# A change to a kernel

A Trainium2 kernel in raw Bass. Each change is traced through the code before it is run; then its result is given, and at the end why.

## The inputs

From the reference program:

~~~python
kernel_name = 'mk_adj_ffn_d1_adj_256_90e4c5'
~~~

The reference program's inputs, by name, type and shape:

~~~text
x: float32 [4096, 256]
adj: float32 [4096, 4096]
L0_gnn_W: float32 [256, 256]
L0_gnn_a: float32 [512]
L0_ffn_Wr: float32 [256, 8]
L0_ffn_br: float32 [8]
L0_ffn_ln_g: float32 [8, 256]
L0_ffn_ln_b: float32 [8, 256]
L0_ffn_W1: float32 [8, 256, 1024]
L0_ffn_b1: float32 [8, 1024]
L0_ffn_W2: float32 [8, 1024, 256]
L0_ffn_b2: float32 [8, 256]
~~~

## The kernel

This version passes the check below. Parts that the changes do not touch are left out, as marked.

~~~python
from contextlib import ExitStack
import concourse.bass as bass
from concourse import mybir
ALU = mybir.AluOpType
ACT = mybir.ActivationFunctionType
F32 = mybir.dt.float32
F16 = mybir.dt.float16
BF16 = mybir.dt.bfloat16
U32 = mybir.dt.uint32
I32 = mybir.dt.int32
P = 128
SLOPE = 0.2
LN_EPS = 1e-5
MASKED = 1.0e15
LOSCALE = 1024.0
PSCALE = 1024.0
def build(nc, x, adj, gnn_w, gnn_a, w_r, b_r, ln_g, ln_b, w1, b1, w2, b2, out):
    N, D = x.shape
    E = w_r.shape[1]
    HID = w1.shape[2]
    T = N // P
    KD = D // P
    HC = HID // P
    G = 4
    GJ = T // G
    GW = GJ * P
    HALF = N // 2
    S = 2
    R = S * P
    REGION = N + R
# ... lines 31 to 36 stand in the diff
    wsplit_dram = nc.dram_tensor("wsplit_dram", [E * CHUNKS, P, 2 * CW], F16, kind="Internal").ap()
    y_dram = nc.dram_tensor("y_dram", [2 * N + FT * R, D], F32, kind="Internal").ap()
    adj_tiles = adj.rearrange("(t p) n -> t p n", p=P)
    x_view = x.rearrange("(t p) d -> p t d", p=P)
    out_view = out.rearrange("(t p) d -> p t d", p=P)
    w1_view = w1.rearrange("e (k p) h -> e k p h", p=P)
    w2_view = w2.rearrange("e (q c p) d -> e q p c d", q=2, p=P)
    y_view = y_dram[0:2 * N, :].rearrange("(t p k) d -> p t (k d)", p=P, k=2)
    with ExitStack() as ctx:
        def sb(name, shape, dt, stack=ctx):
            return stack.enter_context(nc.sbuf_tensor(name, shape, dt))
        def sem(name):
            return ctx.enter_context(nc.semaphore(name))
        def row_like(buffer, start, width):
            return buffer[:, start:start + width]
        tp = [ctx.enter_context(nc.psum_tensor(f"tp{u}", [P, GW], F32)) for u in range(2)]
        acc = [ctx.enter_context(nc.psum_tensor(f"acc{u}", [P, 2 * D], F32)) for u in range(2)]
        xt_ps = ctx.enter_context(nc.psum_tensor("xt_ps", [P, 512], F32))
        rt_ps = ctx.enter_context(nc.psum_tensor("rt_ps", [P, 512], F32))
        x_all = sb("x_all", [P, T, D], F32)
        ident = sb("ident", [P, P], F32)
        top_all = sb("top_all", [P, T, 2], F32)
        gate = sb("gate", [P, 2, T], F32)
        count = sb("count", [P, E], F32)
        table_e = sb("table_e", [1, FT], I32)
        table_row = sb("table_row", [1, FT], I32)
        tail_row = sb("tail_row", [1, E], I32)
        g_cols = sb("g_cols", [P, E, KD], F32)
        b_cols = sb("b_cols", [P, E, KD], F32)
        b1_cols = sb("b1_cols", [P, E, HC], F32)
        front = ExitStack()
        adj_sb = sb("adj_sb", [P, N], F32, front)
        bias_sb = sb("bias_sb", [P, N], BF16, front)
# ... lines 70 to 72 left out
        wh = sb("wh", [P, T, 2, D], F16, front)
# ... lines 74 to 81 left out
        w_r_sb = sb("w_r_sb", [P, KD, E], F32, front)
        b_r_rep = sb("b_r_rep", [P, E], F32, front)
        s_col8 = sb("s_col8", [P, T], F32, front)
        half_neg = sb("half_neg", [P, T], F32, front)
        big = sb("big", [P, 1], F32, front)
# ... lines 87 to 112 left out
        wcat = row_like(sc[1], 0, KD * (D + 2)).rearrange("p (k n) -> p k n", k=KD)
        a_rep = row_like(sc[1], 1024, 2 * D).rearrange("p (k n) -> p k n", k=2)
        wa_rep = row_like(sc[1], 1536, KD * P).rearrange("p (k n) -> p k n", k=KD)
        bst = row_like(sc[1], 2048, T * 6).rearrange("p (t n) -> p t n", t=T)
        mean, var, rstd, s_col, gap = (row_like(sc[1], 2560 + T * k, T) for k in range(5))
        wjunk = row_like(sc[1], 3072, D)
        zrow = sb("zrow", [P, S * ROW], F32, front)
        tb = sb("tb", [1, 3 * E * FT], F32, front)
        iota_t = sb("iota_t", [1, FT], F32, front)
        small = sb("small", [P, 5 * E], F32, front)
        front.close()
        ffn_stack = ExitStack()
# ... lines 125 to 131 stand in the diff
        x_down = sb("x_down", [P, KD * R], F16, ffn_stack)
        hf = sb("hf", [P, HC * R], F32, ffn_stack)
        h_hi = [sb(f"h_hi{u}", [P, HC * R], F16, ffn_stack) for u in range(2)]
        h_lo = [sb(f"h_lo{u}", [P, HC * R], F16, ffn_stack) for u in range(2)]
        y_sb = sb("y_sb", [P, S, D], F32, ffn_stack)
        dump = sb("dump", [P, S], F32, ffn_stack)
# ... lines 138 to 144 stand in the diff
        s_wp = sem("w_chunk_rest_done")
        s_ve1 = sem("ln1_var_eps_done")
        s_ve2 = sem("ln2_var_eps_done")
        s_du = sem("dump_rows_done")
        s_dz = sem("dump_choice_done")
        s_x = [sem(f"x_loaded{c}") for c in range(4)]
        s_par = sem("params_loaded")
        s_pc = sem("pool_consts")
        s_ps = sem("pool_step")
        s_ds = sem("dve_step")
        s_apart = sem("carries_a_register_wait")
        s_st = sem("ln_stats_done")
        s_var = sem("ln_var_done")
        s_rstd = sem("rstd_done")
# ... lines 159 to 161 left out
        s_wa = sem("wa_done")
# ... lines 163 to 167 left out
        s_adj = [sem(f"adj_half_loaded{h}") for h in range(2)]
        s_mk = [sem(f"mask_half_done{h}") for h in range(2)]
# ... lines 170 to 173 left out
        s_b = [sem(f"masked_half_done{h}") for h in range(2)]
# ... lines 175 to 202 left out
        s_tail = sem("tails_zeroed")
        s_d = sem("gate_gap_done")
        s_ge = sem("gate_exp_done")
# ... lines 206 to 212 stand in the diff
        s_xh = sem("ffn_x_split")
        s_g1 = sem("ffn_hidden_half_in_psum")
        s_ge1 = sem("ffn_gelu_half_done")
        s_hc = sem("ffn_h_hi_done")
        s_hh = sem("ffn_hidden_split")
        s_g2 = sem("ffn_y_in_psum")
        s_yc = sem("ffn_y_low_added")
# ... lines 220 to 226 stand in the diff
        block = ctx.enter_context(nc.Block())
        def chain(eng, sem_, base):
            n = [0]
            def link(ins):
                n[0] += 1
                ins.then_inc(sem_, 1)
                eng.wait_ge(sem_, base + n[0])
            return link, n
        def apart(eng):
            eng.sem_inc(s_apart, 1)
# ... lines 237 to 263 stand in the diff
                src = w1_view[e, q] if q < 2 else w2_view[e, q - 2]
                dst = wf[q % 2][:, :]
                if q >= 2:
                    dst = dst.rearrange("p (c d) -> p c d", d=D)
                sp.dma_start(dst, src).then_inc(s_wf[q % 2], 16)
            def store_w(e, q):
                sp.wait_ge(s_wsp, CHUNKS * e + q + 1)
                sp.dma_start(wsplit_dram[CHUNKS * e + q], wsp[q % 2][:, :]).then_inc(s_wst[q % 2], 16)
            load_adj(0, 0)
            load_adj(0, 1)
            with nc.allow_non_contiguous_dma(reason="one column for each partition"):
# ... lines 275 to 280 stand in the diff
                    for h in range(2):
                        if not (last and q == CHUNKS - 1):
                            sp.wait_ge(s_mk[h], i + 1)
                            load_adj(i + 1, h)
                    if not (first and q < 2):
                        sp.wait_ge(s_wsp, i - 1)
# ... lines 287 to 292 left out
            with sp.Fori(1, E - 1) as e:
                tile_step(e)
            tile_step(E - 1, last=True)
            store_w(E - 1, CHUNKS - 1)
            for u in range(2):
                sp.wait_ge(s_wst[u], 16 * E * CHUNKS // 2)
            def load_expert(e):
                sp.dma_start(w_sb[:, e * CHUNKS * 2 * CW:(e + 1) * CHUNKS * 2 * CW].rearrange("p (q n) -> p q n", q=CHUNKS),
                             wsplit_dram[e * CHUNKS:(e + 1) * CHUNKS].rearrange("q p n -> p q n")).then_inc(s_wl[e], 16)
            for h in range(2):
                sp.wait_ge(s_mk[h], T)
            load_expert(0)
            sp.wait_ge(s_m, T)
            sp.wait_ge(s_c, T)
            sp.wait_ge(s_relu, T)
# ... lines 308 to 315 stand in the diff
            for u in range(2):
                sp.wait_ge(s_sc[u], 32 * TO)
            sp.wait_ge(s_av, G * T)
            sp.wait_ge(s_slot, T)
# ... lines 320 to 348 stand in the diff
            pool.memset(tri[:, :], 1.0).then_inc(s_ps, 1)
            pool.memset(half_neg[:, :], -0.5).then_inc(s_ps, 1)
            pool.memset(ones[:, :], 1.0).then_inc(s_ps, 1)
            pool.memset(zrow[:, :], 0.0).then_inc(s_ps, 1)
            pool.wait_ge(s_ps, 5)
            pool.affine_select(out=ident[:, :], in_=ident[:, :], compare_op=ALU.not_equal, fill=1.0, base=0,
                               pattern=[[-1, P]], channel_multiplier=1).then_inc(s_pc, 1)
            pool.affine_select(out=tri[:, :], in_=tri[:, :], compare_op=ALU.is_gt, fill=0.0, base=0,
                               pattern=[[1, P]], channel_multiplier=-1).then_inc(s_pc, 1)
            pool.affine_select(out=off_diag[:, :], in_=ones[:, :], compare_op=ALU.not_equal, fill=0.0, base=0,
                               pattern=[[-1, P]], channel_multiplier=1).then_inc(s_pc, 1)
            pool.iota(iota_e[:, :], [[1, E]], base=0, channel_multiplier=0,
                      allow_small_or_imprecise_dtypes=True).then_inc(s_pc, 1)
            pool.iota(count[:, :], [[REGION, E]], base=0, channel_multiplier=0,
                      allow_small_or_imprecise_dtypes=True).then_inc(s_pc, 1)
            pool.iota(iota_t[:, :], [[1, FT]], base=0, channel_multiplier=0,
# ... lines 365 to 374 stand in the diff
            def cast_w(e, q):
                if not (isinstance(e, int) and e == 0 and q < 2):
                    pool.wait_ge(s_wst[q % 2], 16 * (2 * e + q // 2))
                    apart(pool)
                src = w1_view[e, q] if q < 2 else w2_view[e, q - 2]
                dst = wsp[q % 2][:, 0:CW]
                if q >= 2:
                    dst = dst.rearrange("p (c d) -> p c d", d=D)
                pool.dma_start(dst, src).then_inc(s_wc[q % 2], 16)
            def split_w(e, q):
# ... lines 385 to 388 left out
                pool.tensor_tensor(wf[u][:, :], wf[u][:, :], wsp[u][:, 0:CW], ALU.subtract).then_inc(s_wp, 1)
                pool.wait_ge(s_wp, i + 1)
                apart(pool)
                pool.tensor_scalar(wsp[u][:, CW:2 * CW], wf[u][:, :], LOSCALE, 0.0, ALU.mult, ALU.add).then_inc(s_wsp, 1)
            def rstd1(n):
                pool.wait_ge(s_mv1, n + 1)
                apart(pool)
                pool.tensor_scalar(rs1[:, 0:1], mv1[:, 1:2], 1.0, LN_EPS, ALU.mult, ALU.add).then_inc(s_ve1, 1)
                pool.wait_ge(s_ve1, n + 1)
                pool.tensor_tensor(rs1[:, 1:2], rs1[:, 0:1], half_neg[:, 0:1], ALU.pow).then_inc(s_r1, 1)
            def rstd2(n):
                pool.wait_ge(s_mv2, n + 1)
                apart(pool)
                pool.tensor_scalar(rs2[:, 0:1], mv2[:, 1:2], 1.0, LN_EPS, ALU.mult, ALU.add).then_inc(s_ve2, 1)
                pool.wait_ge(s_ve2, n + 1)
                pool.tensor_tensor(rs2[:, 1:2], rs2[:, 0:1], half_neg[:, 0:1], ALU.pow).then_inc(s_r2, 1)
            def copy_row(n, u):
# ... lines 406 to 408 left out
                pool.tensor_copy(row_a[u][:, D:ROW], dest[:, bass.ds(n, 1), 0]).then_inc(s_rows, 1)
                pool.tensor_copy(row_b[u][:, D:ROW], dest[:, bass.ds(n, 1), 1]).then_inc(s_rows, 1)
            def scatter_rows(n, u):
# ... lines 412 to 414 left out
                for k, rows in enumerate((row_a, row_b)):
                    pool.indirect_dma_start(
                        out=rows_dram[:, :], out_offset=bass.IndirectOffsetOnAxis(ap=slot[u][:, k:k + 1], axis=0),
                        in_=rows[u][:, :], in_offset=None).then_inc(s_sc[u], 16)
# ... lines 419 to 439 left out
            with pool.Fori(1, E - 1) as e:
# ... lines 441 to 444 left out
            for u in range(2):
                pool.wait_ge(s_sc[u], 32 * TO)
            pool.wait_ge(s_av, G * T)
# ... lines 448 to 461 stand in the diff
                if within(t, 2, FT):
# ... lines 463 to 469 stand in the diff
                apart(pool)
                for s in range(S):
                    pool.indirect_dma_start(
# ... lines 473 to 486 stand in the diff
        def _(pe):
            pe.wait_ge(s_pc, 7)
            def project_t(i, u):
# ... lines 490 to 492 left out
                for k in range(KD):
                    m = pe.transpose(tp[u][:, k * P:(k + 1) * P], xn[u][:, k * P:(k + 1) * P], ident[:, :])
                m.then_inc(s_xnt_ps, 1)
            def project(i, u):
# ... lines 497 to 500 left out
                for k in range(KD):
                    pe.matmul(tp[u][:, 512:512 + D + 2], xnt[u][:, k * P:(k + 1) * P], wcat[:, k, :],
                              start=(k == 0), stop=(k == KD - 1))
                for k in range(KD):
                    m = pe.matmul(acc[u][:, 0:P], wa_rep[:, k, :], xnt[u][:, k * P:(k + 1) * P],
                                  start=(k == 0), stop=(k == KD - 1))
                m.then_inc(s_wh, 1)
            pe.wait_ge(s_wa, 1)
            def first_step(i, u):
# ... lines 510 to 513 left out
            steps(pe, first_step)
            def p_transpose(i, u, g):
# ... lines 516 to 519 left out
                for c in range(GJ):
                    m = pe.transpose(tp[g % 2][:, c * P:(c + 1) * P], sc[u][:, (GJ * g + c) * P:(GJ * g + c + 1) * P], ident[:, :])
# ... lines 522 to 533 left out
            def router_t(i):
                pe.wait_ge(s_xl, i + 1)
                for k in range(KD):
                    m = pe.transpose(xt_ps[:, k * P:(k + 1) * P], xn[0][:, k * P:(k + 1) * P], ident[:, :])
                m.then_inc(s_xlp, 1)
            def router_mm(i):
# ... lines 540 to 542 left out
                for k in range(KD):
                    m = pe.matmul(rt_ps[:, 0:E], xnt[0][:, k * P:(k + 1) * P], w_r_sb[:, k, :], start=(k == 0), stop=(k == KD - 1))
# ... lines 545 to 549 left out
            def attend(i, u):
# ... lines 551 to 565 left out
                if within(i, 2, T + 1):
                    router_pos(i - 2)
                if within(i, 1, T):
# ... lines 569 to 581 stand in the diff
            def up(t):
                e = expert_of(t)
                pe.wait_ge(s_wr, e + 1)
                pe.wait_ge(s_xh, t + 1)
                for c in range(HC):
                    if c % (HC // 2) == 0 and within(t, 1, FT):
                        pe.wait_ge(s_ge1, 2 * t - 1 + c // (HC // 2))
                    o = tp[c // 4][:, (c % 4) * R:(c % 4 + 1) * R]
                    for k in range(KD):
                        at = e * (CHUNKS * 2 * CW) + k * 2 * CW + c * P
                        w_hi = w_sb[:, bass.ds(at, P)]
                        w_lo = w_sb[:, bass.ds(at + CW, P)]
                        cols = slice(k * R, (k + 1) * R)
                        pe.matmul(o, w_hi, x_hi[:, cols], start=(k == 0), stop=False)
                        pe.matmul(o, w_hi, x_lo[:, cols], start=False, stop=False)
                        m = pe.matmul(o, w_lo, x_down[:, cols], start=False, stop=(k == KD - 1))
                    if c % (HC // 2) == HC // 2 - 1:
                        m.then_inc(s_g1, 1)
            def down(t, u):
                e = expert_of(t)
                pe.wait_ge(s_hh, t + 1)
                if within(t, 1, FT):
                    pe.wait_ge(s_y, t)
                for c in range(HC):
                    w_both = w_blocks[:, bass.ds(e * CHUNKS + 2 + c // 4, 1), :, (c % 4) * D:(c % 4 + 1) * D].rearrange("p a z n -> p (a z) n")
                    w_hi = w_both[:, 0, :]
                    for s in range(S):
                        pe.matmul(acc[s][:, :], h_hi[u][:, c * R + s * P:c * R + (s + 1) * P], w_both,
                                  start=(c == 0), stop=False, skip_group_check=True)
                    for s in range(S):
                        m = pe.matmul(acc[s][:, 0:D], h_lo[u][:, c * R + s * P:c * R + (s + 1) * P], w_hi,
                                      start=False, stop=(c == HC - 1), skip_group_check=True)
                m.then_inc(s_g2, 1)
# ... lines 615 to 641 stand in the diff
                    if within(i, 2, T):
                        act.wait_ge(s_wh, i - 1)
                    act.activation(xnt[u][:, :], tp[u][:, 0:D], ACT.Copy).then_inc(s_xnt, 1)
                if within(i, 1, T):
                    n, v = i - 1, 1 - u
                    act.wait_ge(s_wh, n + 1)
# ... lines 648 to 660 stand in the diff
                act.activation(sc[u][:, 0:HALF], t_row[:, 0:HALF], ACT.Relu, bias=s_col8[:, bass.ds(n, 1)],
                               scale=1.0 - SLOPE).then_inc(s_relu, 1)
            def exps(n, u, h):
                if h == 0:
                    act.wait_ge(s_m, n + 1)
                cols = slice(h * HALF, (h + 1) * HALF)
                act.activation(sc[u][:, cols], sc[u][:, cols], ACT.Exp, bias=neg_m[u][:, 0:1], scale=1.0,
                               accum_out=rsum[u][:, h:h + 1]).then_inc(s_e[h], 1)
            def p_hi(i, g):
# ... lines 670 to 672 left out
                act.activation(pt_hi[g][:, :], tp[g % 2][:, :], ACT.Copy, scale=PSCALE).then_inc(s_hi, 1)
            def router(n):
                act.wait_ge(s_xlp, n + 1)
                act.activation(xnt[0][:, :], xt_ps[:, 0:D], ACT.Copy).then_inc(s_xlt, 1)
            def attend(i, u):
# ... lines 678 to 682 left out
                if within(i, 0, T - 3):
                    mask(i + 2, 0)
# ... lines 685 to 692 left out
                if within(i, 0, T - 3):
                    mask(i + 2, 1)
                if now:
                    p_hi(i, 3)
                if within(i, 0, T - 2):
                    exps(i + 1, 1 - u, 1)
# ... lines 699 to 719 stand in the diff
                e = expert_of(t)
                act.wait_ge(s_xtp, t + 1)
                if within(t, 1, FT):
                    act.wait_ge(s_xh, t)
                for k in range(KD):
                    ins = act.activation(xg[:, k * R:(k + 1) * R], xt_ps[:, k * R:(k + 1) * R], ACT.Identity,
                                         bias=b_cols[:, bass.ds(e, 1), k], scale=g_cols[:, bass.ds(e, 1), k])
                ins.then_inc(s_xg, 1)
            def gelu(t):
                e = expert_of(t)
                for c in range(HC):
                    if c % (HC // 2) == 0:
                        act.wait_ge(s_g1, 2 * t + 1 + c // (HC // 2))
                        if c == 0 and within(t, 1, FT):
                            act.wait_ge(s_hh, t)
                    ins = act.activation(hf[:, c * R:(c + 1) * R], tp[c // 4][:, (c % 4) * R:(c % 4 + 1) * R], ACT.Gelu,
                                         bias=b1_cols[:, bass.ds(e, 1), c])
                    if c % (HC // 2) == HC // 2 - 1:
                        ins.then_inc(s_ge1, 1)
            act.wait_ge(s_tab, 1)
            for u in range(2):
# ... lines 741 to 778 stand in the diff
                    link(dve.tensor_tensor_reduce(wjunk, wcat[:, k, 0:D], a_rep[:, h, :], 1.0, 0.0,
# ... lines 780 to 803 stand in the diff
            dve.wait_ge(s_s8, 1)
            dve.wait_ge(s_wh, T)
            dve.sem_inc(s_s8, 1)
            dve.wait_ge(s_tr, 2 * T)
            def scores(n, u):
                if within(n, 2, T):
                    dve.wait_ge(s_t, G * (n - 1))
                dve.scalar_tensor_tensor(out=sc[u][:, HALF:N], in0=t_row[:, HALF:N], scalar=s_col8[:, bass.ds(n, 1)],
                                         in1=t2_row[:, HALF:N], op0=ALU.add, op1=ALU.max).then_inc(s_c, 1)
            def masked(n, u, h):
                if h == 0:
                    for k in range(2):
                        dve.wait_ge(s_mk[k], n + 1)
                    diag = bias_sb[:, bass.ds(n * P, P)]
                    dve.tensor_tensor(diag, diag, off_diag[:, :], ALU.mult).then_inc(s_dg, 1)
# ... lines 819 to 822 left out
                cols = slice(h * HALF, (h + 1) * HALF)
                dve.tensor_tensor_reduce(sc[u][:, cols], sc[u][:, cols], bias_sb[:, cols], 1.0, -3.0e38,
                                         ALU.subtract, ALU.max, mx[:, h:h + 1]).then_inc(s_b[h], 1)
                if h == 1:
                    for k in range(2):
                        dve.wait_ge(s_b[k], n + 1)
                    dve.tensor_scalar(neg_m[u][:, :], mx[:, 0:1], mx[:, 1:2], -1.0, ALU.max, ALU.mult).then_inc(s_m, 1)
            def p_lo(i, g):
                dve.wait_ge(s_hi, G * i + g + 1)
                dve.scalar_tensor_tensor(out=pt_lo[g][:, :], in0=tp[g % 2][:, :], scalar=PSCALE, in1=pt_hi[g][:, :],
                                         op0=ALU.mult, op1=ALU.subtract).then_inc(s_lo, 1)
            LINKS = {1: 5, 2: 1, 4: 5, 5: 2}
            def post(i, u, stage):
                link, n = chain(dve, s_post[stage], i * LINKS.get(stage, 0))
                xi = tile_of(i)
                if stage == 1:
                    dve.wait_ge(s_av, G * i + G)
                    dve.wait_ge(s_e[1], i + 1)
                    link(dve.tensor_scalar(rinv[:, 0:1], rsum[u][:, 0:1], rsum[u][:, 1:2], PSCALE, ALU.add, ALU.mult))
                    link(dve.reciprocal(rinv[:, 1:2], rinv[:, 0:1]))
                    link(dve.scalar_tensor_tensor(out=xi, in0=acc[u][:, 0:D], scalar=rinv[:, 1:2], in1=xi, op0=ALU.mult, op1=ALU.add))
                    link(dve.scalar_tensor_tensor(out=xi, in0=acc[u][:, D:2 * D], scalar=rinv[:, 1:2], in1=xi, op0=ALU.mult,
                                                  op1=ALU.add))
# ... lines 846 to 851 left out
                if stage == 2:
# ... lines 853 to 855 left out
                    dve.tensor_scalar(xn[0][:, :], xi, mv1[:, 0:1], rs1[:, 1:2], ALU.subtract, ALU.mult).then_inc(s_xl, 1)
# ... lines 857 to 861 left out
                if stage == 3:
# ... lines 863 to 866 left out
                    dve.tensor_scalar(row_a[u][:, 0:D], xn[0][:, :], mv2[:, 0:1], rs2[:, 1:2], ALU.subtract,
                                      ALU.mult).then_inc(s_row, 1)
                if stage == 4:
# ... lines 870 to 875 left out
                    dve.tensor_copy(top_all[:, bass.ds(i, 1), :].rearrange("p a d -> p (a d)"), top8[:, 0:2]).then_inc(s_top, 1)
# ... lines 877 to 879 left out
                    dve.tensor_tensor(oh[:, :], oh1[:, :], oh2[:, :], ALU.add).then_inc(s_oh, 1)
# ... lines 881 to 921 left out
            dve.tensor_copy(tail_row[0:1, :], count[0:1, :]).then_inc(s_tail_in, 1)
# ... lines 923 to 936 left out
            ex, row, past = (tb[:, (2 * E + k) * FT:(2 * E + k + 1) * FT] for k in range(3))
# ... lines 938 to 945 left out
            dve.tensor_copy(table_row[0:1, :], row).then_inc(s_tab, 1)
            dve.wait_ge(s_top, T)
            dve.tensor_tensor(gate[:, 0, :], top_all[:, :, 1], top_all[:, :, 0], ALU.subtract).then_inc(s_d, 1)
# ... lines 949 to 952 left out
            for u in range(2):
                dve.wait_ge(s_sc[u], 32 * TO)
            def split_x(t):
                dve.wait_ge(s_xg, t + 1)
# ... lines 957 to 959 left out
                dve.tensor_scalar(x_down[:, :], xg[:, :], 1.0 / LOSCALE, None, ALU.mult).then_inc(s_xc, 1)
                dve.wait_ge(s_xc, 2 * t + 2)
                dve.tensor_tensor(x_lo[:, :], xg[:, :], x_hi[:, :], ALU.subtract).then_inc(s_xh, 1)
            def split_h(t, u):
# ... lines 964 to 968 left out
                dve.tensor_tensor(h_lo[u][:, :], hf[:, :], h_hi[u][:, :], ALU.subtract).then_inc(s_hh, 1)
            def result(t):
                e = dve.value_load(table_e[0:1, bass.ds(t, 1)], min_val=0, max_val=E - 1)
                dve.wait_ge(s_g2, t + 1)
                if within(t, 1, FT):
                    dve.wait_ge(s_ysc, 16 * S * t)
                for s in range(S):
                    dve.scalar_tensor_tensor(out=y_sb[:, s, :], in0=acc[s][:, D:2 * D], scalar=1.0 / LOSCALE,
                                             in1=b2_rep[:, bass.ds(e * D, D)], op0=ALU.mult, op1=ALU.add).then_inc(s_yc, 1)
                dve.wait_ge(s_yc, S * t + S)
                for s in range(S):
                    ins = dve.tensor_tensor(y_sb[:, s, :], acc[s][:, 0:D], y_sb[:, s, :], ALU.add)
                ins.then_inc(s_y, 1)
# ... lines 982 to 985 left out
            def pair(t):
                split_x(t + 1)
                result(t - 1)
                split_h(t, 1)
                split_x(t + 2)
                result(t)
                split_h(t + 1, 0)
            pair(1)
            with dve.Fori(1, FT // 2 - 1) as o:
                pair(2 * o + 1)
            split_x(FT - 1)
            result(FT - 3)
            split_h(FT - 2, 1)
# ... lines 999 to 1020 stand in the diff
    import numpy as _np
    import concourse.bacc as _bacc
    from concourse import mybir as _mybir
# ... lines 1024 to 1035 left out
~~~

## The check

Each version is built for the chip and then run in the instruction-level simulator with its race detector on. The run must end, and the outputs must be finite and agree with the reference within bounds. A version can fail by a data race, a semaphore race, a deadlock, NaN or inf, wrong values, a read of memory that it has not written, or a refusal by the build. The simulator fills memory that was never written with NaN and refuses most reads of bytes that still belong to an earlier tile.

## Change 1, to the kernel above

~~~diff
--- before.py
+++ after.py
@@ -31,6 +31,10 @@
     ROW = D + 1
     CHUNKS = 4
     CW = KD * HID // 2
+    XC = 4
+    TC = T // XC
+    YC = 8
+    YT = T // YC
     FT = 2 * N // R + E - 1
     assert D == 256 and HID == 1024 and E == 8 and CW == 1024 and T % 4 == 0 and FT % 2 == 1
     rows_dram = nc.dram_tensor("rows_dram", [E * REGION, ROW], F32, kind="Internal").ap()
@@ -125,7 +129,7 @@
         w_sb = sb("w_sb", [P, E * CHUNKS * 2 * CW], F16, ffn_stack)
         w_blocks = w_sb[:, :].rearrange("p (b z n) -> p b z n", z=2, n=CW)
         b2_rep = sb("b2_rep", [P, E * D], F32, ffn_stack)
-        xs = sb("xs", [P, S, ROW], F32, ffn_stack)
+        xs = [sb(f"xs{u}", [P, S, ROW], F32, ffn_stack) for u in range(2)]
         xg = sb("xg", [P, KD * R], F32, ffn_stack)
         x_hi = sb("x_hi", [P, KD * R], F16, ffn_stack)
         x_lo = sb("x_lo", [P, KD * R], F16, ffn_stack)
@@ -138,7 +142,7 @@
         dz = sb("dz", [P, S], F32, ffn_stack)
         yidx = [sb(f"yidx{u}", [P, S], U32, ffn_stack) for u in range(2)]
         ffn_stack.close()
-        yb = [sb(f"yb{u}", [P, 2, 2 * D], F32) for u in range(2)]
+        y_all = sb("y_all", [P, T, 2 * D], F32)
         s_sx = sem("s_col_copied")
         s_top = sem("top_logits_kept")
         s_te = sem("table_of_experts_done")
@@ -206,7 +210,7 @@
         s_wl = [sem(f"w_loaded{e}") for e in range(E)]
         s_wr = sem("w_ready_in_order")
         s_b2 = sem("b2_loaded")
-        s_xs = sem("xs_loaded")
+        s_xs = [sem(f"xs_loaded{u}") for u in range(2)]
         s_xtp = sem("ffn_xt_in_psum")
         s_xg = sem("ffn_xt_scaled")
         s_xc = sem("ffn_x_hi_done")
@@ -220,7 +224,7 @@
         s_y = sem("ffn_y_done")
         s_yi = sem("ffn_index_done")
         s_ysc = sem("y_scattered")
-        s_yb = [sem(f"y_back{u}") for u in range(2)]
+        s_yb = [sem(f"y_back{c}") for c in range(YC)]
         s_cb = sem("first_choice_added")
         s_fin = sem("final_done")
         s_out = sem("out_stored")
@@ -237,27 +241,24 @@
         def within(i, first, last):
             return not isinstance(i, int) or first <= i <= last
         TO = T // 2
-        def steps(eng, body):
+        def steps(eng, body, stops={}):
             for i in range(4):
                 body(i, i % 2)
-            with eng.Fori(2, TO - 1) as o:
-                body(2 * o, 0)
-                body(2 * o + 1, 1)
+            edges = sorted({4, T - 2} | set(stops))
+            for a, b in zip(edges, edges[1:]):
+                if a in stops:
+                    stops[a]()
+                with eng.Fori(a // 2, b // 2) as o:
+                    body(2 * o, 0)
+                    body(2 * o + 1, 1)
             for i in range(T - 2, T + 2):
                 body(i, i % 2)
         @block.sync
         def _(sp):
-            TC = T // 4
-            for c in range(4):
+            sp.dma_start(wcat[:, :, 0:D], gnn_w.rearrange("(k p) n -> p k n", p=P)).then_inc(s_par, 16)
+            sp.dma_start(a_rep[:, :, :], gnn_a.rearrange("(o k d) -> o k d", o=1, k=2).broadcast_to([P, 2, D])).then_inc(s_par, 16)
+            for c in range(XC):
                 sp.dma_start(x_all[:, c * TC:(c + 1) * TC, :], x_view[:, c * TC:(c + 1) * TC, :]).then_inc(s_x[c], 16)
-            params = [
-                (wcat[:, :, 0:D], gnn_w.rearrange("(k p) n -> p k n", p=P)),
-                (a_rep[:, :, :], gnn_a.rearrange("(o k d) -> o k d", o=1, k=2).broadcast_to([P, 2, D])),
-                (w_r_sb[:, :, :], w_r.rearrange("(k p) e -> p k e", p=P)),
-                (b_r_rep[:, :], b_r.rearrange("(o e) -> o e", o=1).broadcast_to([P, E])),
-            ]
-            for dst, src in params:
-                sp.dma_start(dst, src).then_inc(s_par, 16)
             def load_adj(i, h):
                 sp.dma_start(adj_sb[:, h * HALF:(h + 1) * HALF], adj_tiles[i, :, h * HALF:(h + 1) * HALF]).then_inc(s_adj[h], 16)
             def load_w(e, q):
@@ -275,6 +276,8 @@
                 sp.dma_start(g_cols[:, :, :], ln_g.rearrange("e (k p) -> p e k", p=P)).then_inc(s_par, 16)
                 sp.dma_start(b_cols[:, :, :], ln_b.rearrange("e (k p) -> p e k", p=P)).then_inc(s_par, 16)
                 sp.dma_start(b1_cols[:, :, :], b1.rearrange("e (c p) -> p e c", p=P)).then_inc(s_par, 16)
+            sp.dma_start(w_r_sb[:, :, :], w_r.rearrange("(k p) e -> p k e", p=P)).then_inc(s_par, 16)
+            sp.dma_start(b_r_rep[:, :], b_r.rearrange("(o e) -> o e", o=1).broadcast_to([P, E])).then_inc(s_par, 16)
             def tile_step(e, first=False, last=False):
                 for q in range(CHUNKS):
                     i = CHUNKS * e + q
@@ -308,8 +311,8 @@
             sp.wait_ge(s_add, T)
             load_expert(1)
             sp.wait_ge(s_tail_in, 1)
-            rows = [sp.value_load(tail_row[0:1, k:k + 1], min_val=0, max_val=E * REGION - R) for k in range(E)]
-            for row in rows:
+            for k in range(E):
+                row = sp.value_load(tail_row[0:1, k:k + 1], min_val=0, max_val=E * REGION - R)
                 sp.dma_start(rows_dram[bass.ds(row, R), :].rearrange("(s p) d -> p s d", p=P),
                              zrow[:, :].rearrange("p (s d) -> p s d", s=S)).then_inc(s_tail, 16)
             sp.wait_ge(s_tail, 16 * E)
@@ -320,29 +323,20 @@
             sp.wait_ge(s_tab, 1)
             sp.wait_ge(s_d, 1)
             sp.dma_start(b2_rep[:, :], b2.rearrange("(o e) d -> o (e d)", o=1).broadcast_to([P, E * D])).then_inc(s_b2, 16)
+            for u in range(2):
+                sp.wait_ge(s_xs[u], 16)
             for e in range(E):
                 sp.wait_ge(s_wl[e], 16)
                 sp.sem_inc(s_wr, 1)
                 if e + 2 < E:
                     load_expert(e + 2)
             sp.wait_ge(s_ysc, 16 * S * FT)
-            def load_y(o, u):
-                if not isinstance(o, int):
-                    sp.wait_ge(s_fin, 2 * o + u - 1)
-                sp.dma_start(yb[u][:, :, :], y_view[:, bass.ds((2 * o + u) * 2, 2), :]).then_inc(s_yb[u], 16)
-            def store_out(o, u):
-                sp.wait_ge(s_fin, 2 * o + u + 1)
-                sp.dma_start(out_view[:, bass.ds((2 * o + u) * 2, 2), :], x_all[:, bass.ds((2 * o + u) * 2, 2), :]).then_inc(s_out, 16)
-            load_y(0, 0)
-            load_y(0, 1)
-            with sp.Fori(1, T // 4) as o:
-                store_out(o - 1, 0)
-                load_y(o, 0)
-                store_out(o - 1, 1)
-                load_y(o, 1)
-            store_out(T // 4 - 1, 0)
-            store_out(T // 4 - 1, 1)
-            sp.wait_ge(s_out, 16 * T // 2)
+            for c in range(YC):
+                sp.dma_start(y_all[:, c * YT:(c + 1) * YT, :], y_view[:, c * YT:(c + 1) * YT, :]).then_inc(s_yb[c], 16)
+            for c in range(YC):
+                sp.wait_ge(s_fin, c + 1)
+                sp.dma_start(out_view[:, c * YT:(c + 1) * YT, :], x_all[:, c * YT:(c + 1) * YT, :]).then_inc(s_out, 16)
+            sp.wait_ge(s_out, 16 * YC)
         @block.gpsimd
         def _(pool):
             pool.memset(ident[:, :], 0.0).then_inc(s_ps, 1)
@@ -365,10 +359,12 @@
                       allow_small_or_imprecise_dtypes=True).then_inc(s_pc, 1)
             pool.iota(dest[:, :, :], [[2 * P, T], [1, 2]], base=1, channel_multiplier=2,
                       allow_small_or_imprecise_dtypes=True).then_inc(s_pc, 1)
-            pool.wait_ge(s_var, 1)
-            pool.tensor_scalar(rstd, var, 1.0, LN_EPS, ALU.mult, ALU.add).then_inc(s_ps, 1)
-            pool.wait_ge(s_ps, 6)
-            pool.tensor_tensor(rstd, rstd, half_neg[:, :], ALU.pow).then_inc(s_rstd, 1)
+            for c in range(XC):
+                cols = slice(c * TC, (c + 1) * TC)
+                pool.wait_ge(s_var, c + 1)
+                pool.tensor_scalar(rstd[:, cols], var[:, cols], 1.0, LN_EPS, ALU.mult, ALU.add).then_inc(s_ps, 1)
+                pool.wait_ge(s_ps, 6 + c)
+                pool.tensor_tensor(rstd[:, cols], rstd[:, cols], half_neg[:, cols], ALU.pow).then_inc(s_rstd, 1)
             def scores(n, u):
                 pool.wait_ge(s_relu, n + 1)
                 pool.tensor_tensor(sc[u][:, 0:HALF], sc[u][:, 0:HALF], t2_row[:, 0:HALF], ALU.add).then_inc(s_add, 1)
@@ -448,14 +444,15 @@
             pool.wait_ge(s_d, 1)
             pool.iota(dump[:, :], [[P, S]], base=2 * N + 1, channel_multiplier=1,
                       allow_small_or_imprecise_dtypes=True).then_inc(s_du, 1)
-            def index(t, u):
-                pool.wait_ge(s_xs, 16 * (t + 1))
+            def index(o, u):
+                t = 2 * o + u
+                pool.wait_ge(s_xs[u], 16 * (o + 1))
                 pool.wait_ge(s_du, t + 1)
                 if within(t, 1, FT):
                     pool.wait_ge(s_yi, S * t)
                 for s in range(S):
                     apart(pool)
-                    pool.tensor_scalar(dz[:, s:s + 1], xs[:, s, D:ROW], 0.0, dump[:, s:s + 1], ALU.is_equal, ALU.mult).then_inc(s_dz, 1)
+                    pool.tensor_scalar(dz[:, s:s + 1], xs[u][:, s, D:ROW], 0.0, dump[:, s:s + 1], ALU.is_equal, ALU.mult).then_inc(s_dz, 1)
                 pool.wait_ge(s_dz, S * t + S)
                 apart(pool)
                 pool.tensor_scalar(dump[:, :], dump[:, :], 1.0, float(R), ALU.mult, ALU.add).then_inc(s_du, 1)
@@ -463,7 +460,7 @@
                     pool.wait_ge(s_ysc, 16 * S * (t - 1))
                     apart(pool)
                 for s in range(S):
-                    pool.tensor_scalar(yidx[u][:, s:s + 1], xs[:, s, D:ROW], -1.0, dz[:, s:s + 1], ALU.add, ALU.add).then_inc(s_yi, 1)
+                    pool.tensor_scalar(yidx[u][:, s:s + 1], xs[u][:, s, D:ROW], -1.0, dz[:, s:s + 1], ALU.add, ALU.add).then_inc(s_yi, 1)
             def scatter_y(t, u):
                 pool.wait_ge(s_yi, S * t + S)
                 pool.wait_ge(s_y, t + 1)
@@ -473,14 +470,14 @@
                         out=y_dram[:, :], out_offset=bass.IndirectOffsetOnAxis(ap=yidx[u][:, s:s + 1], axis=0),
                         in_=y_sb[:, s, :], in_offset=None).then_inc(s_ysc, 16)
             index(0, 0)
-            index(1, 1)
+            index(0, 1)
             scatter_y(0, 0)
             with pool.Fori(1, FT // 2) as o:
-                index(2 * o, 0)
+                index(o, 0)
                 scatter_y(2 * o - 1, 1)
-                index(2 * o + 1, 1)
+                index(o, 1)
                 scatter_y(2 * o, 0)
-            index(FT - 1, 0)
+            index(FT // 2, 0)
             scatter_y(FT - 2, 1)
             scatter_y(FT - 1, 0)
         @block.tensor
@@ -569,13 +566,13 @@
                     router_t(i - 1)
             pe.wait_ge(s_whl, T)
             steps(pe, attend)
-            def ffn_t(t):
-                pe.wait_ge(s_xs, 16 * (t + 1))
-                if within(t, 1, FT):
-                    pe.wait_ge(s_xg, t)
+            def ffn_t(o, u):
+                pe.wait_ge(s_xs[u], 16 * (o + 1))
+                if within(2 * o + u, 1, FT):
+                    pe.wait_ge(s_xg, 2 * o + u)
                 for k in range(KD):
                     for s in range(S):
-                        m = pe.transpose(xt_ps[:, k * R + s * P:k * R + (s + 1) * P], xs[:, s, k * P:(k + 1) * P], ident[:, :])
+                        m = pe.transpose(xt_ps[:, k * R + s * P:k * R + (s + 1) * P], xs[u][:, s, k * P:(k + 1) * P], ident[:, :])
                 m.then_inc(s_xtp, 1)
             def expert_of(t):
                 return pe.value_load(table_e[0:1, bass.ds(t, 1)], min_val=0, max_val=E - 1)
@@ -615,27 +612,33 @@
             pe.wait_ge(s_tab, 1)
             for u in range(2):
                 pe.wait_ge(s_sc[u], 32 * TO)
-            ffn_t(0)
+            ffn_t(0, 0)
             up(0)
-            ffn_t(1)
-            def pair(t):
-                up(t)
-                ffn_t(t + 1)
-                down(t - 1, 0)
-                up(t + 1)
-                ffn_t(t + 2)
-                down(t, 1)
-            pair(1)
+            ffn_t(0, 1)
+            def pair(o):
+                up(2 * o + 1)
+                ffn_t(o + 1, 0)
+                down(2 * o, 0)
+                up(2 * o + 2)
+                ffn_t(o + 1, 1)
+                down(2 * o + 1, 1)
+            pair(0)
             with pe.Fori(1, FT // 2 - 1) as o:
-                pair(2 * o + 1)
+                pair(o)
             up(FT - 2)
-            ffn_t(FT - 1)
+            ffn_t(FT // 2, 0)
             down(FT - 3, 0)
             up(FT - 1)
             down(FT - 2, 1)
             down(FT - 1, 0)
         @block.scalar
         def _(act):
+            def mask(n, h):
+                act.wait_ge(s_adj[h], 16 * (n + 1))
+                if within(n, 1, T):
+                    act.wait_ge(s_b[h], n)
+                cols = slice(h * HALF, (h + 1) * HALF)
+                act.activation(bias_sb[:, cols], adj_sb[:, cols], ACT.Relu, bias=big[:, 0:1], scale=-3.0e38).then_inc(s_mk[h], 1)
             def first_step(i, u):
                 if within(i, 0, T - 1):
                     act.wait_ge(s_xnt_ps, i + 1)
@@ -648,13 +651,8 @@
                     act.activation(wh[:, bass.ds(n, 1), 0, :], tp[v][:, 512:512 + D], ACT.Copy).then_inc(s_whh, 1)
                     act.activation(t_row[:, bass.ds(n * P, P)], acc[v][:, 0:P], ACT.Copy).then_inc(s_tr, 1)
                     act.activation(t2_row[:, bass.ds(n * P, P)], acc[v][:, 0:P], ACT.Copy, scale=SLOPE).then_inc(s_tr, 1)
-            steps(act, first_step)
-            def mask(n, h):
-                act.wait_ge(s_adj[h], 16 * (n + 1))
-                if within(n, 1, T):
-                    act.wait_ge(s_b[h], n)
-                cols = slice(h * HALF, (h + 1) * HALF)
-                act.activation(bias_sb[:, cols], adj_sb[:, cols], ACT.Relu, bias=big[:, 0:1], scale=-3.0e38).then_inc(s_mk[h], 1)
+            act.wait_ge(s_ds, 1)
+            steps(act, first_step, {T // 2: lambda: [mask(0, h) for h in range(2)]})
             def relu_branch(n, u):
                 if within(n, 2, T):
                     act.wait_ge(s_t, G * (n - 2) + 2)
@@ -699,21 +697,19 @@
             act.wait_ge(s_s8, 2)
             act.wait_ge(s_tr, 2 * T)
             relu_branch(0, 0)
-            mask(0, 0)
-            mask(0, 1)
             relu_branch(1, 1)
             mask(1, 0)
-            mask(1, 1)
             exps(0, 0, 0)
             exps(0, 0, 1)
+            mask(1, 1)
             steps(act, attend)
             act.wait_ge(s_d, 1)
             act.activation(gate[:, 1, :], gate[:, 0, :], ACT.Exp).then_inc(s_ge, 1)
-            def load_x(t):
-                if not isinstance(t, int):
-                    act.wait_ge(s_yi, S * t)
-                row = act.value_load(table_row[0:1, bass.ds(t, 1)], min_val=0, max_val=E * REGION - R)
-                act.dma_start(xs[:, :, :], rows_dram[bass.ds(row, R), :].rearrange("(s p) d -> p s d", p=P)).then_inc(s_xs, 16)
+            def load_x(o, u):
+                if within(o, 1, FT):
+                    act.wait_ge(s_yi, S * (2 * o + u - 1))
+                row = act.value_load(table_row[0:1, bass.ds(2 * o + u, 1)], min_val=0, max_val=E * REGION - R)
+                act.dma_start(xs[u][:, :, :], rows_dram[bass.ds(row, R), :].rearrange("(s p) d -> p s d", p=P)).then_inc(s_xs[u], 16)
             def expert_of(t):
                 return act.value_load(table_e[0:1, bass.ds(t, 1)], min_val=0, max_val=E - 1)
             def scaled(t):
@@ -741,38 +737,29 @@
                 act.wait_ge(s_sc[u], 32 * TO)
             act.wait_ge(s_tail, 16 * E)
             act.wait_ge(s_av, G * T)
-            load_x(0)
+            load_x(0, 0)
+            load_x(0, 1)
             scaled(0)
-            act.wait_ge(s_yi, S)
-            load_x(1)
-            scaled(1)
-            gelu(0)
-            with act.Fori(2, FT) as t:
-                load_x(t)
-                scaled(t)
-                gelu(t - 1)
+            def pair(o, last=False):
+                scaled(2 * o + 1)
+                gelu(2 * o)
+                load_x(o + 1, 0)
+                scaled(2 * o + 2)
+                gelu(2 * o + 1)
+                if not last:
+                    load_x(o + 1, 1)
+            pair(0)
+            with act.Fori(1, FT // 2 - 1) as o:
+                pair(o)
+            pair(FT // 2 - 1, last=True)
             gelu(FT - 1)
         @block.vector
         def _(dve):
             def tile_of(i):
                 return x_all[:, bass.ds(i, 1), :].rearrange("p a d -> p (a d)")
-            TC = T // 4
-            for c in range(4):
-                dve.wait_ge(s_x[c], 16)
-                with dve.Fori(c * TC, (c + 1) * TC) as i:
-                    dve.bn_stats(bst[:, bass.ds(i, 1), :].rearrange("p a d -> p (a d)"), tile_of(i)).then_inc(s_st, 1)
-            dve.memset(big[:, :], MASKED).then_inc(s_ds, 1)
-            dve.wait_ge(s_st, T)
-            link, n = chain(dve, s_ds, 1)
-            link(dve.tensor_tensor(mean, bst[:, :, 1], bst[:, :, 4], ALU.add))
-            link(dve.tensor_tensor(gap, bst[:, :, 1], bst[:, :, 4], ALU.subtract))
-            link(dve.tensor_tensor(var, bst[:, :, 2], bst[:, :, 5], ALU.add))
-            link(dve.scalar_tensor_tensor(out=gap, in0=gap, scalar=D / 4.0, in1=gap, op0=ALU.mult, op1=ALU.mult))
-            link(dve.tensor_tensor(var, var, gap, ALU.add))
-            dve.tensor_scalar(mean, mean, 0.5, None, ALU.mult).then_inc(s_ds, 1)
-            dve.tensor_scalar(var, var, 1.0 / D, None, ALU.mult).then_inc(s_var, 1)
-            n[0] += 1
-            dve.wait_ge(s_par, 16 * 7)
+            link, n = chain(dve, s_ds, 0)
+            link(dve.memset(big[:, :], MASKED))
+            dve.wait_ge(s_par, 16 * 2)
             dve.wait_ge(s_pc, 7)
             for k in range(KD):
                 for h in range(2):
@@ -780,24 +767,42 @@
                                                   ALU.mult, ALU.add, wcat[:, k, D + h:D + h + 1]))
             for k in range(KD):
                 ins = dve.tensor_scalar(wa_rep[:, k, :], ones[:, :], wcat[:, k, D + 1:D + 2], None, ALU.mult)
-                if k == KD - 1:
-                    ins.then_inc(s_wa, 1)
-            base = 1 + n[0]
-            dve.wait_ge(s_wa, 1)
-            dve.wait_ge(s_rstd, 1)
+            ins.then_inc(s_wa, 1)
+            def moments(c):
+                dve.wait_ge(s_x[c], 16)
+                for i in range(c * TC, (c + 1) * TC):
+                    ins = dve.bn_stats(bst[:, i, :], x_all[:, i, :])
+                link(ins)
+                m, v, g = (buffer[:, c * TC:(c + 1) * TC] for buffer in (mean, var, gap))
+                b = bst[:, c * TC:(c + 1) * TC, :]
+                dve.tensor_tensor(m, b[:, :, 1], b[:, :, 4], ALU.add)
+                dve.tensor_tensor(g, b[:, :, 1], b[:, :, 4], ALU.subtract)
+                link(dve.tensor_tensor(v, b[:, :, 2], b[:, :, 5], ALU.add))
+                link(dve.scalar_tensor_tensor(out=g, in0=g, scalar=D / 4.0, in1=g, op0=ALU.mult, op1=ALU.mult))
+                link(dve.tensor_tensor(v, v, g, ALU.add))
+                dve.tensor_scalar(v, v, 1.0 / D, None, ALU.mult).then_inc(s_var, 1)
+                link(dve.tensor_scalar(m, m, 0.5, None, ALU.mult))
             def first_step(i, u):
                 if within(i, 0, T - 1):
                     if within(i, 2, T):
                         dve.wait_ge(s_xnt_ps, i - 1)
                     dve.tensor_scalar(xn[u][:, :], tile_of(i), mean[:, bass.ds(i, 1)], rstd[:, bass.ds(i, 1)],
                                       ALU.subtract, ALU.mult).then_inc(s_xn, 1)
-                if within(i, 1, T):
-                    n, v = i - 1, 1 - u
+                if within(i, 2, T + 1):
+                    n = i - 2
                     dve.wait_ge(s_whh, n + 1)
-                    dve.tensor_copy(s_col[:, bass.ds(n, 1)], tp[v][:, 512 + D:512 + D + 1]).then_inc(s_sx, 1)
-                    dve.tensor_tensor(wh[:, bass.ds(n, 1), 1, :], tp[v][:, 512:512 + D], wh[:, bass.ds(n, 1), 0, :],
+                    dve.tensor_copy(s_col[:, bass.ds(n, 1)], tp[u][:, 512 + D:512 + D + 1]).then_inc(s_sx, 1)
+                    dve.tensor_tensor(wh[:, bass.ds(n, 1), 1, :], tp[u][:, 512:512 + D], wh[:, bass.ds(n, 1), 0, :],
                                       ALU.subtract).then_inc(s_whl, 1)
-            steps(dve, first_step)
+            def next_moments(c):
+                dve.wait_ge(s_rstd, c)
+                if c < XC:
+                    moments(c)
+            moments(0)
+            next_moments(1)
+            dve.wait_ge(s_wa, 1)
+            steps(dve, first_step, {(c - 2) * TC + 4: lambda c=c: next_moments(c) for c in range(2, XC + 1)})
+            base = n[0]
             dve.wait_ge(s_whl, T)
             dve.wait_ge(s_sx, T)
             dve.tensor_scalar(s_col8[:, :], s_col, 1.0 - SLOPE, None, ALU.mult).then_inc(s_s8, 1)
@@ -999,22 +1004,17 @@
             result(FT - 2)
             split_h(FT - 1, 0)
             result(FT - 1)
-            def combine(o, u):
-                i = 2 * o + u
-                dve.wait_ge(s_yb[u], 16 * (o + 1))
+            for c in range(YC):
+                dve.wait_ge(s_yb[c], 16)
                 for k in range(2):
-                    for r in range(2):
-                        xi = tile_of(2 * i + r)
-                        ins = dve.scalar_tensor_tensor(out=xi, in0=yb[u][:, r, k * D:(k + 1) * D],
-                                                       scalar=gate[:, k, bass.ds(2 * i + r, 1)], in1=xi,
+                    for r in range(YT):
+                        i = c * YT + r
+                        if k == 1 and r == 0:
+                            dve.wait_ge(s_cb, c + 1)
+                        ins = dve.scalar_tensor_tensor(out=x_all[:, i, :], in0=y_all[:, i, k * D:(k + 1) * D],
+                                                       scalar=gate[:, k, i:i + 1], in1=x_all[:, i, :],
                                                        op0=ALU.mult, op1=ALU.add)
-                        if k == 0 and r == 1:
-                            ins.then_inc(s_cb, 1)
-                            dve.wait_ge(s_cb, i + 1)
-                ins.then_inc(s_fin, 1)
-            with dve.Fori(0, T // 4) as o:
-                combine(o, 0)
-                combine(o, 1)
+                    ins.then_inc(s_cb if k == 0 else s_fin, 1)
 _INS = ["x", "adj", "L0_gnn_W", "L0_gnn_a", "L0_ffn_Wr", "L0_ffn_br", "L0_ffn_ln_g", "L0_ffn_ln_b",
         "L0_ffn_W1", "L0_ffn_b1", "L0_ffn_W2", "L0_ffn_b2"]
 def kernel(**inputs):
~~~

### Trace

1. Hunks, in order:
 - Constants XC, TC, YC, YT.
 - `xs` becomes two buffers; `yb` becomes `y_all`, [P, T, 2D].
 - `s_xs` becomes a pair and `s_yb` has eight semaphores.
 - `steps` gains `stops`.
 - SP: `wcat` and `a_rep` load first; `w_r_sb` and `b_r_rep` move after `b1_cols`; tail rows are loaded one by one; there is a wait on `s_xs`; y loads and out stores go by chunk.
 - Pool: rstd per chunk; `index(o, u)` on `xs[u]`.
 - PE: `ffn_t(o, u)` and `pair` are renumbered.
 - ACT: `mask` moves up, with mask 0 at a stop; `load_x` prefetches.
 - DVE: `s_par` wait 112 becomes 32, moments go per chunk, the `wh` low part lags by two, and the combine goes by chunk.

2. Sizes. `up` uses `tp[c // 4]` with (c % 4)·R columns, so GW = 1024, GJ = 8, T = 32, N = 4096; R = 256, FT = 39, TC = 8, YT = 4.
 Space in bytes: the persistent buffers printed come to 32768 + 512 + 256 + 256 + 32 + 156 + 156 + 32 + 64 + 64 + 256 = 34552. The FFN stack is 131072 + 8192 + 4112 (xs) + 2048 + 3072 + 8192 + 16384 + 2048 + 32 = 175152. The total is 209704 against about 208 KiB usable, before padding. `y_all` needs 65536 on top of the persistent part. It fits.

3. `y_all` lies over `w_sb`. Could a y load land while PE still reads weights? SP first does `sp.wait_ge(s_ysc, 16 * S * FT)`; the last scatter waits `s_y` 39, which follows `s_g2` 39 from `down(38)`, the last PE work. Each chunk has its own `s_yb[c]`. The combine waits `s_cb` c+1 between k = 0 and k = 1, and the store waits `s_fin` c+1, both from DVE alone in order: chunk 0 gives 1, chunk 4 gives 5, chunk 7 gives 8. The end wait of 128 counts every store. Closed.

4. `xs[u]` reuse. `load_x(0,0)` and `load_x(0,1)` fill tiles 0 and 1. In `pair(0)`, `scaled(1)` needs `s_xtp` 2, so PE has transposed tile 0; `load_x(1,0)` waits `s_yi` 2, so index of tile 0 has read its flag column. Middle trip o = 9: tile 20 waits `s_yi` 38, index 18 done, and `scaled(19)` saw tile 18 transposed. Last trip: `pair(18, last=True)` loads tile 38 and skips 39. Tile 2 raises `s_xs[0]` only after index 0 saw 16, so no two loads share one semaphore in flight. SP's own `s_xs[u]` wait of 16 is satisfied by the first load of each buffer. This is sound.

5. `steps` with stops. For DVE the edges are 4, 12, 20, 30. Before step 4 `next_moments(2)` waits `s_rstd` 2, covering tiles 0 to 15; the stop at 12 waits 3 (tiles to 23), and the stop at 20 waits 4 (tiles to 31). All tiles have rstd before use. Pool waits `s_ps` 6 + c after five memsets, so 6, 7, 8, 9: matches. The `mean` and `var` links precede the reads. For ACT the edges are 4, 16, 30 with `mask(0, h)` at 16; `act.wait_ge(s_ds, 1)` covers `big`, since the memset is the first link. `base = n[0]` now counts all links since zero.

6. The lag of two. At step i DVE writes `xn[u]`, then reads `tp[u][:, 512:...]` of tile i-2, which has the same parity. Does PE wait for a low part that DVE reaches only later? PE's project waits (497 to 500) are left out. If project(n) needs the low part of n-2, DVE does it in step n after `xn(n)`, which needs only `s_xnt_ps` n-1. No cycle appears in the printed lines.

7. Now the parameters. The `s_par` increments on SP are `wcat`, `a_rep`, then `g_cols`, `b_cols`, `b1_cols`, `w_r_sb`, `b_r_rep`: seven DMAs of 16, 112 in all. Between the second and the third SP issues the four x loads and `load_adj(0, 0)`, `load_adj(0, 1)`. Neither the hunk nor the printed lines between contain a wait by SP. So all seven may be in flight together on one semaphore.

8. DVE had `dve.wait_ge(s_par, 16 * 7)`, met only by the full sum. It now has `dve.wait_ge(s_par, 16 * 2)`. Can 32 be reached without `wcat` and `a_rep` both landed? The Trainium skill (DMA: Bandwidth & Descriptors) states that a DMA's 16 increments come from separate engines finishing independently, that an HWDGE copy using fewer than 16 engines has the rest of its count written at once, and that completion is not FIFO per issuing engine. Example: `wcat` 16, `a_rep` 10, `g_cols` 6 gives 32 with six engines of `a_rep` outstanding. The same skill page warns of two DMAs in flight sharing a semaphore. Does any wait on the issuing side forbid it? SP issues `g_cols` without waiting for DVE or for the first two loads; DVE's only earlier item is the memset of `big`. Nothing separates the increments, so the wait of 32 can be met by different sets of increments.

9. The removed 112 also stood for the other five loads. PE's `router_mm` reads `w_r_sb` and ACT reads `g_cols`, `b_cols` and `b1_cols`. In the passing code PE's `pe.wait_ge(s_wa, 1)` inherited completion through DVE's wait. Now `s_wa` inherits only a count of 32, and the diff adds no other wait on `s_par`. Unless another wait covers their loads, those reads are not ordered after them. They occur much later in the run, after the first DVE wait on `s_par`, so any fault there would lie behind the first.

10. Weighing. Buffer reuse, space, chunk counts and loop edges all close on printed lines. The shared `s_par` wait at 32 with seven unordered loads does not: it is ambiguous on every schedule, by construction, and it is the first thing DVE does after the memset. The unordered reads of `wcat` through that wait would be data races, but the ambiguous wait comes before them. The forecast is that the check reports a semaphore race on `s_par`.

Verdict before the run: it fails with a semaphore race (chance of passing: 6 in 100).

### Result

The version failed with a semaphore race.

~~~text
SemaphoreRace: DVE (I-6040) waits for semaphore $112 params_loaded >= 32, which can be met by SP (I-52) (incremented it to 16), SP (I-53) (incremented it to 32) and also by SP (I-53) (incremented it to 32), SP (I-60) (incremented it to 48): on hardware the wait may pass after either.
~~~

## Trying a fix

Steps 7 and 8 found it: SP's I-52 and I-53 load `wcat` and `a_rep`, while unordered I-60 also counts toward DVE's `s_par` 32. SP must finish those two before issuing the other five; step 9's readers get a wait for 112.

~~~diff
--- before.py
+++ after.py
@@ -273,4 +273,5 @@
             load_adj(0, 0)
             load_adj(0, 1)
+            sp.wait_ge(s_par, 16 * 2)
             with nc.allow_non_contiguous_dma(reason="one column for each partition"):
                 sp.dma_start(g_cols[:, :, :], ln_g.rearrange("e (k p) -> p e k", p=P)).then_inc(s_par, 16)
@@ -566,4 +567,5 @@
                     router_t(i - 1)
             pe.wait_ge(s_whl, T)
+            pe.wait_ge(s_par, 16 * 7)
             steps(pe, attend)
             def ffn_t(o, u):
@@ -734,4 +736,5 @@
                         ins.then_inc(s_ge1, 1)
             act.wait_ge(s_tab, 1)
+            act.wait_ge(s_par, 16 * 7)
             for u in range(2):
                 act.wait_ge(s_sc[u], 32 * TO)
@@ -805,4 +808,5 @@
             base = n[0]
             dve.wait_ge(s_whl, T)
+            dve.wait_ge(s_par, 16 * 7)
             dve.wait_ge(s_sx, T)
             dve.tensor_scalar(s_col8[:, :], s_col, 1.0 - SLOPE, None, ALU.mult).then_inc(s_s8, 1)
~~~

The five later increments now follow the two that make 32, so only `wcat` and `a_rep` can meet DVE's wait. PE, DVE and ACT each wait for all 112 before the router and the feed-forward part. No semaphore or buffer is added, and SP waits on nothing that depends on its own later work. The remaining risk is a second fault in the lagged `wh` path or in the enlarged overlays, whose left-out lines cannot be checked; a pass is likely. Chance of passing: 79 in 100.

The patched version passed the check.

The run confirms the pair of fixes, SP's wait for 32 and the waits for 112, not each wait alone; it was not run on a chip. The patch cures the fault. "SP must finish those two" is too strong: a second semaphore would also serve. The loads that SP issues after its wait no longer overlap with `wcat` and `a_rep`; the x loads and the first two `load_adj` calls, issued before it, still may. ACT's own wait stands only before the feed-forward part, after its router work, and repeats DVE's, since ACT already waits for `s_s8` 2. No printed line reads `b_r_rep`, so for that load the placement of the waits rests on the passing run.

## Why change 1 failed

A count below the full sum proves particular loads only if no other load's increment can supply it; the Trainium skill (DMA: Bandwidth & Descriptors) gives the ground. Before the change, the wait of 112 was the full sum of seven loads.

A chip could be harmed: stale `wcat` or `a_rep` would need one DMA engine to lag far behind the others; not run.

The trace in hindsight. The forecast was right. Step 8 decided it, resting on step 7. The recounted sums hold: 32 and 112 on `s_par`, 209704 bytes, `s_yi` 38 for tile 20, `s_ps` 6 to 9, DVE edges 4, 12, 20 and 30. Step 6 rested on the left-out `project` lines, and step 2's fit left padding and unprinted buffers out; the patched version keeps those lines, and its pass settles both for the check only. Step 9's later readers have waits for 112 in the patched version; no run shows a fault there by itself.

To carry over. When a wait on a semaphore shared by several DMAs in flight is lowered below their full sum, check whether another DMA's increments, ordered neither after the wait nor after the increments that it counts, can supply the count, and which reads elsewhere relied on the full wait.
